# A change to a kernel

A Trainium2 kernel in raw Bass. Each change is traced through the code before it is run; then its result is given, and at the end why.

## The inputs

The reference program's inputs, by name, type and shape:

~~~text
L0_attn_x: float32 [32, 256, 128]
L0_attn_w_qkv: float32 [384, 128]
L0_attn_b_qkv: float32 [384]
L0_attn_w1_write: float32 [64, 128]
L0_attn_w2_write: float32 [64, 128]
L0_attn_w1_read: float32 [64, 128]
L0_attn_w2_read: float32 [64, 128]
L0_attn_w_out: float32 [128, 128]
L0_attn_b_out: float32 [128]
L0_attn_decay_logits: float32 [16]
L0_attn_bias_scale: float32 [16]
L0_ffn_Wg: float32 [128, 8]
L0_ffn_W1: float32 [8, 128, 256]
L0_ffn_W2: float32 [8, 128, 256]
L0_ffn_W3: float32 [8, 256, 128]
L0_c: float32 [32, 128]
L0_wmod: float32 [128, 768]
~~~

## The kernel

This version passes the check below. Parts that the changes do not touch are left out, as marked.

~~~python
import concourse.bass as bass
from concourse import mybir
from contextlib import ExitStack
fp32 = mybir.dt.float32
f32r = mybir.dt.float32r
bf16 = mybir.dt.bfloat16
i32 = mybir.dt.int32
u32 = mybir.dt.uint32
ALU = mybir.AluOpType
ACT = mybir.ActivationFunctionType
AX = mybir.AxisListType
P = 128
NB, T, D = 32, 256, 128
H, DH, PD = 16, 8, 4
NT = T // P
E, HF = 8, 256
NS, NM, NR = 6, 14, 6
COMP_K = ((0, 3, 0), (3, 2, 1), (5, 1, 2))
COMP_Q = ((0, 3, 0), (3, 2, 0), (5, 1, 0))
CAP = NB * T + P
ROW = D + 2
TILES = 136
RING = 8
XROWS = E * CAP + 8 * P
YROWS = 2 * NB * T + 16 * P
NV = NM + NR
RAW0 = NS * NM
TOP = NS * NV
SCALE = float(DH) ** -0.5
EPS = 1e-5
MASK = -1e30
class Signal:
    def __init__(self, sem, per):
        self.sem, self.per = sem, per
def wait(eng, signal, batch, k=None):
    value = batch * signal.per + (signal.per if k is None else k)
    if not isinstance(value, int) or value > 0:
        eng.wait_ge(signal.sem, value)
# ... lines 39 to 52 stand in the diff
    return slice(start, start + count) if isinstance(start, int) else bass.ds(start, count)
def one(batch):
    return span(batch, 1)
def live(batch):
    return not isinstance(batch, int) or 0 <= batch < NB
def before(n, b):
    bank, m = JOBS[n][3], n
    while True:
        m -= 1
        if m < 0:
            m, b = len(JOBS) - 1, b - 1
        if JOBS[m][3] == bank and live(b + JOBS[m][2]):
            return JOBS[m][1], b + JOBS[m][2]
        if isinstance(b, int) and b < -5:
            return None
def iterations(engine, body):
    for b in range(-4, 4):
        body(b, b % 2)
    with engine.Fori(2, NB // 2 - 2) as i:
        body(i * 2, 0)
        body(i * 2 + 1, 1)
# ... lines 74 to 80 stand in the diff
        def sb(stack, name, shape, dt=fp32):
            return stack.enter_context(nc.sbuf_tensor(name, shape, dt))
        held = []
        def sem(name):
            held.append(nc.alloc_semaphore(name=name))
            return held[-1]
        def release(mark):
            with nc.Block() as block:
                @block.gpsimd
                def _(pool):
                    nc.clear_and_free_semaphores(held[mark:])
            del held[mark:]
        def signal(name, per=1):
            return Signal(sem(name), per)
        x_all = sb(whole, "x_all", [P, NB * NT * D])
        run = sb(whole, "run", [P, E], bf16)
        onesb = sb(whole, "onesb", [P, P], bf16)
        ecol = sb(whole, "ecol", [P, E])
        tile_no = sb(whole, "tile_no", [1, TILES])
        pads = sb(whole, "pads", [P, 16, ROW])
        xg = nc.dram_tensor("xg", (XROWS, ROW), fp32).ap()
        yab = nc.dram_tensor("yab", (YROWS, D), fp32).ap()
        kq_rows = [nc.dram_tensor(f"kq_rows{n}", (2, TOP, H, T), bf16).ap() for n in range(2)]
        mod_rows = nc.dram_tensor("mod_rows", (NB, 3 * D), fp32).ap()
        mod = sb(whole, "mod", [P, 6, NB])
        ident = sb(whole, "ident", [P, P])
        mod_stored, zeros_stored = sem("mod_stored"), sem("zeros_stored")
        attention = whole.enter_context(ExitStack())
        a = lambda name, shape, dt=fp32: sb(attention, name, shape, dt)
        w_proj = a("w_proj", [P, 640])
        w_outT = a("w_outT", [P, P])
# ... lines 112 to 132 left out
def setup(nc, stack, sem, sb, v):
    x, mod, ident = v["x"], v["mod"], v["ident"]
    w_proj, decay = v["w_proj"], v["decay"]
    with stack:
# ... lines 137 to 165 left out
        with nc.Block() as block:
# ... lines 167 to 177 left out
            def _(pool):
# ... lines 179 to 217 left out
                for n in range(2):
                    for kq, half in ((0, 1), (1, 0)):
                        main = v["kq_rows"][n][kq, 0:RAW0].rearrange("(s r) h t -> r h s t", s=NS)[DH:NM]
# ... lines 221 to 331 left out
def attend(nc, whole, stack, sb, sem, signal, v):
# ... lines 333 to 337 left out
    with stack.enter_context(ExitStack()):
# ... lines 339 to 360 left out
        st1 = a("st1", [P, NT, 6]); mv1 = a("mv1", [P, NT, 2]); ve1 = a("ve1", [P, NT]); rs1 = a("rs1", [P, NT])
        st2 = a("st2", [P, NT, 6]); mv2 = a("mv2", [P, NT, 2]); ve2 = a("ve2", [P, NT]); rs2 = a("rs2", [P, NT])
        xhat = a("xhat", [P, NT, D])
# ... lines 364 to 375 left out
        attnT = a("attnT", [P, T])
# ... lines 377 to 391 left out
        ready = {j: signal("ready_" + j) for _, j, _, _ in JOBS}
        used = {j: signal("used_" + j) for _, j, _, _ in JOBS}
        sp_settled, dve_settled, pool_settled, init = sem("sp_settled"), sem("dve_settled"), sem("pool_settled"), sem("init")
        stats, var, rstd, normed = signal("stats", 2), signal("var"), signal("rstd"), signal("normed")
        stats2, var2, rstd2, normed2 = signal("stats2", 2), signal("var2"), signal("rstd2"), signal("normed2")
        norm_step, norm_step2 = signal("norm_step", 2), signal("norm_step2", 3)
# ... lines 398 to 403 left out
        rows_loaded = [signal(f"rows_loaded{n}", 48) for n in range(2)]
        pre_ready, maxed = signal("pre_ready", 8), signal("maxed", 8)
# ... lines 406 to 428 left out
        with nc.Block() as block:
            @block.sync
            def _(sp):
                def hold(signal, batch, k=None):
                    wait(sp, signal, batch, k)
                    settle(sp, sp_settled)
                def mod_rows(jb, par):
                    hold(staged, jb - 2)
                    sp.dma_start(mod_row[par][:].rearrange("p m d -> p (m d)"),
                                 v["mod_rows"][one(jb), 0:2 * D].broadcast_to([P, 2 * D])).then_inc(mod_loaded[par].sem, 16)
                def slots(par, kq, rows):
                    if rows == "raw":
                        return kq_rows[par][kq, RAW0:TOP].rearrange("(s r) h t -> (r h) s t", s=NS)
                    main = kq_rows[par][kq, 0:RAW0].rearrange("(s r) h t -> r h s t", s=NS)
                    main = main[0:DH] if rows == "dims" else main[DH:NM]
                    return main.rearrange("r h s t -> (r h) s t")
                def spread(dst, parts, kq, done):
                    for s0, count, part in COMP_K if kq == 0 else COMP_Q:
                        src = parts[:, part:part + 1].broadcast_to([parts.shape[0], count, parts.shape[2]]) if kq == 0 else parts[:, 0:count]
                        sp.dma_start(dst[:, s0:s0 + count], src).then_inc(done, 16)
                def store_dims(jb, par):
                    hold(dim_low, jb)
                    for kq in range(2):
                        spread(slots(par, kq, "dims"), dim_part[:, :, kq], kq, dims_stored.sem)
                def store_lines(jb, par):
                    hold(line_low, jb)
                    for kq in range(2):
                        half = slice(kq * P, kq * P + P)
                        spread(slots(par, kq, "raw"), line_part[:, :, kq * T:(kq + 1) * T], kq, lines_stored.sem)
                        spread(slots(par, kq, "decayed")[:, :, half], line_part[:, :, 2 * T + kq * P:2 * T + (kq + 1) * P], kq, lines_stored.sem)
                def load_rows(jb, par, half):
                    heads = slice(8 * half, 8 * half + 8)
                    hold(dims_stored, jb)
                    hold(lines_stored, jb)
                    hold(sc_ready, jb - 2, 4 * half + 4)
                    hold(inc_ready, jb - 2, 4 * half + 4)
                    hold(pre_ready, jb - 2, 4 * half + 4)
                    done = rows_loaded[half].sem
                    sp.dma_start(KT[par][0:TOP, heads, :], kq_rows[par][0, :, heads, :]).then_inc(done, 16)
                    sp.dma_start(QF[par][0:RAW0, heads, :], kq_rows[par][1, 0:RAW0, heads, :]).then_inc(done, 16)
                    sp.dma_start(QI[par][RAW0:TOP, heads, :], kq_rows[par][1, RAW0:TOP, heads, :]).then_inc(done, 16)
                def load_peaks(jb, par, half):
                    hold(used[f"max{half}"], jb)
                    sp.dma_start(QF[par][TOP:TOP + 3, 8 * half:8 * half + 8, :], peakT[half][:]).then_inc(peak_loaded[half].sem, 16)
                def body(b, par):
                    if live(b + 1):
                        load_rows(b + 1, 1 - par, 1)
                    if live(b):
                        load_peaks(b, par, 1)
                    if live(b + 2):
                        store_lines(b + 2, par)
                        load_rows(b + 2, par, 0)
                    if live(b + 1):
                        load_peaks(b + 1, 1 - par, 0)
                    if live(b - 1):
                        mod_rows(b - 1, 1 - par)
                    if live(b + 3):
                        store_dims(b + 3, 1 - par)
                sp.wait_ge(v["mod_stored"], 16)
                sp.wait_ge(v["zeros_stored"], 16 * 4)
                sp.wait_ge(init, 2)
                iterations(sp, body)
            @block.tensor
            def _(pe):
                def incidences(b, par, p):
                    if p % 4 == 0:
                        wait(pe, rows_loaded[p // 4], b)
                    wait(pe, weighed, b, p)
                    for n in range(2):
                        h = 2 * p + n
                        for t in range(NT):
                            blk = slice(t * P, (t + 1) * P)
                            last = nc.tensor.matmul(inc[:, n, t, :], KT[par][:, h, blk], QI[par][:, h, blk],
                                                    start=True, stop=True)
                    last.then_inc(inc_ready.sem, 1)
                def scores(b, par, p):
                    wait(pe, exped, b, p)
                    if p % 4 == 0:
                        wait(pe, peak_loaded[p // 4], b)
                    for n in range(2):
                        h = 2 * p + n
                        nc.tensor.matmul(sc[:, n, 0:T], KT[par][:, h, 0:P], QF[par][:, h, :], start=True, stop=False)
                        nc.tensor.matmul(sc[:, n, T:3 * P], KT[par][:, h, P:T], QF[par][:, h, P:T], start=False, stop=False)
                        last = nc.tensor.matmul(diagonal(sc, n), causal[:], identb[:].unsqueeze(1).broadcast_to([P, 2, P]),
                                                start=False, stop=True)
                    last.then_inc(sc_ready.sem, 1)
                def prescores(b, par, p):
                    if p % 4 == 0:
                        wait(pe, rows_loaded[p // 4], b)
                    wait(pe, maxed, b, p)
                    for n in range(2):
                        h = 2 * p + n
                        nc.tensor.matmul(pre[:, n, 0:P], QF[par][0:TOP, h, 0:P], KT[par][0:TOP, h, 0:P], start=True, stop=False)
                        nc.tensor.matmul(pre[:, n, P:3 * P], QF[par][0:TOP, h, P:T], KT[par][0:TOP, h, :], start=False, stop=False)
                        last = nc.tensor.matmul(diagonal(pre, n), identb[:], causal[:].unsqueeze(1).broadcast_to([P, 2, P]),
                                                start=False, stop=True)
                    last.then_inc(pre_ready.sem, 1)
                def values_out(b, par, p):
                    if p == 0:
                        wait(pe, used["v"], b)
                    if p % 4 == 0:
# ... lines 530 to 539 left out
                def job(n, b, par):
# ... lines 541 to 547 left out
                    if name == "norm":
                        wait(pe, normed, jb)
                        for t in range(NT):
                            last = nc.tensor.transpose(B[:, t * P:(t + 1) * P], xhat[:, t, :], ident[:])
                    elif name == "kq":
                        wait(pe, used["norm"], jb)
# ... lines 554 to 556 left out
                    elif name[:-1] == "line" and name != "lineT":
                        t = int(name[-1])
                        wait(pe, used["norm"], jb)
                        nc.tensor.matmul(B[:, 64:256], hT[par][:, 1 + t * P:1 + (t + 1) * P], w_proj[:, 448:640], start=True, stop=True)
                        last = nc.tensor.matmul(B[:, 0:64], hT[par][:, t * P:(t + 1) * P], w_proj[:, 384:448], start=True, stop=True)
                    elif name == "lineT":
# ... lines 563 to 566 left out
                    elif name == "v":
                        wait(pe, used["norm"], jb)
# ... lines 569 to 583 left out
                    elif name == "attnT":
                        wait(pe, used["head1"], jb)
                        for t in range(NT):
                            last = nc.tensor.transpose(B[:, t * P:(t + 1) * P], attn[:, t, :], ident[:])
                    elif name == "out":
                        wait(pe, used["attnT"], jb)
                        last = nc.tensor.matmul(B[:, 0:T], w_outT[:], attnT[:], start=True, stop=True)
                    elif name == "res":
                        wait(pe, used["out"], jb)
                        for t in range(NT):
                            last = nc.tensor.transpose(B[:, t * P:(t + 1) * P], yT[:, t * P:(t + 1) * P], ident[:])
                    elif name == "norm2":
                        wait(pe, staged, jb)
                        for t in range(NT):
                            last = nc.tensor.transpose(B[:, t * P:(t + 1) * P], stage[par][:, t, 0, 0:D], ident[:])
                    elif name == "rank":
                        wait(pe, hot_added, jb)
                        wait(pe, run_added, jb - 1)
                        nc.tensor.matmul(B[:, 0:NT * E], trib[:], hot_sum[:].rearrange("p t e -> p (t e)"),
                                         start=True, stop=False)
                        nc.tensor.matmul(B[:, E:2 * E], onesb[:], hot_sum[:, 0, :], start=False, stop=False)
                        last = nc.tensor.matmul(B[:, 0:NT * E].rearrange("p (t e) -> p t e", t=NT), onesb[:],
                                                run[:].unsqueeze(1).broadcast_to([P, NT, E]), start=False, stop=True)
                    elif name == "route":
                        wait(pe, used["norm2"], jb)
                        for t in range(NT):
                            last = nc.tensor.matmul(B[:, t * E:(t + 1) * E], h2T[:, t * P:(t + 1) * P], v["wg_sb"][:],
                                                    start=True, stop=True)
                    last.then_inc(ready[name].sem, 1)
                def body(b, par):
                    for p in range(8):
                        if p == 0 and live(b) and not live(b - 1):
                            incidences(b, par, 0)
                        if live(b):
                            scores(b, par, p)
                        if p < 7 and live(b):
                            incidences(b, par, p + 1)
                        if p == 7 and live(b) and live(b + 1):
                            incidences(b + 1, 1 - par, 0)
                        small = [n for n, (slot, name, off, bk) in enumerate(JOBS) if slot == p]
                        for n in small[:1]:
# ... lines 625 to 631 stand in the diff
                            values_out(b, par, p - 1)
                        if p == 0 and live(b - 1):
                            values_out(b - 1, 1 - par, 7)
                        for n in small[2:]:
                            job(n, b, par)
                pe.wait_ge(init, 2)
                iterations(pe, body)
            @block.vector
            def _(dve):
                def body(b, par):
                    for p in range(8):
                        if p == 0 and live(b) and not live(b - 1):
                            weigh(b, 0)
                        if live(b):
                            wait(dve, sc_ready, b, p + 1)
                            wait(dve, weighed, b, p + 1)
                            diag = sc[:, :, 0:512].rearrange("p n (t k) -> p n t k", t=2)[:, :, :, 0:P]
                            nc.vector.tensor_tensor(diag, diag, tt[p % 2][:], ALU.add).then_inc(added.sem, 1)
                        if p < 7 and live(b):
                            weigh(b, p + 1)
                        if p == 7 and live(b) and live(b + 1):
                            weigh(b + 1, 0)
                        pb, pp = prescore(b, p)
                        if live(pb):
                            half, i = pp // 4, 2 * (pp % 4)
                            wait(dve, pre_ready, pb, pp + 1)
                            nc.vector.reduce_max(peak[half][:, i:i + 2, :],
                                                 pre[:, :, 0:3 * P].rearrange("p n (g k) -> p n g k", g=3), AX.X)\
                              .then_inc(maxed.sem, 1)
                            if pp % 4 == 3:
                                split_peaks(pb, half)
                        extras(b, par, p)
                def weigh(b, p):
                    wait(dve, inc_ready, b, p + 1)
                    wait(dve, added, b, p - 1)
                    nc.vector.tensor_tensor(
                        tt[p % 2][:], inc[:], decay[:, 2 * p:2 * p + 2, :].unsqueeze(2).broadcast_to([P, 2, NT, P]),
                        ALU.mult).then_inc(weighed.sem, 1)
                def split_peaks(jb, half):
                    wait(dve, maxed, jb, 4 * half + 4)
                    q = peak_q[:].rearrange("p t h -> p h t")
                    nc.vector.tensor_tensor(q, peak[half][:, :, 0:2], peak[half][:, :, 0:3:2], ALU.max).then_inc(peak_step.sem, 1)
                    wait(dve, peak_step, jb, 4 * half + 1)
                    wait(dve, ready[f"max{half}"], jb - 1)
                    part = peak_part[half]
                    nc.vector.tensor_scalar(part[:, :, 0, :], peak_q[:], -1.0, None, ALU.mult).then_inc(peak_step.sem, 1)
                    wait(dve, peak_step, jb, 4 * half + 2)
                    nc.vector.scalar_tensor_tensor(out=peak_rest[:, 0], in0=peak_q[:], scalar=-1.0, in1=part[:, :, 0, :],
                                                   op0=ALU.mult, op1=ALU.subtract).then_inc(peak_step.sem, 1)
                    wait(dve, peak_step, jb, 4 * half + 3)
                    nc.vector.tensor_copy(part[:, :, 1, :], peak_rest[:, 0]).then_inc(peak_step.sem, 1)
                    wait(dve, peak_step, jb, 4 * half + 4)
                    nc.vector.tensor_tensor(part[:, :, 2, :], peak_rest[:, 0], part[:, :, 1, :], ALU.subtract).then_inc(peak_split.sem, 1)
                def first_stats(jb):
                    wait(dve, normed, jb - 1)
                    settle(dve, dve_settled)
                    for t in range(NT):
                        nc.vector.bn_stats(st1[:, t, :], x_all[:, span(jb * T + t * D, D)]).then_inc(stats.sem, 1)
                    wait(dve, stats, jb, 2)
                    wait(dve, rstd, jb - 1)
                    settle(dve, dve_settled)
                    for t in range(NT):
# ... lines 694 to 700 stand in the diff
                        wait(dve, used["route"], jb)
                        settle(dve, dve_settled)
                        for t in range(NT):
                            last = nc.vector.max(top[:, t, :], lg[:, t, :])
                        last.then_inc(route_step.sem, 1)
                        wait(dve, route_step, jb, 1)
                        settle(dve, dve_settled)
                        for t in range(NT):
                            last = nc.vector.max_index(topi[:, t, :], top[:, t, :], lg[:, t, :])
                        last.then_inc(route_step.sem, 1)
                        wait(dve, gap_exp, jb - 1)
                        nc.vector.tensor_tensor(gap[:], top[:, :, 1], top[:, :, 0], ALU.subtract).then_inc(gapped.sem, 1)
                        wait(dve, route_step, jb, 2)
                        nc.vector.tensor_copy(topf[:], topi[:]).then_inc(route_step.sem, 1)
                    if p == 1 and live(b - 1):
                        heads_norm(b - 1, 1)
                    if p == 1 and live(b - 3):
                        jb = b - 3
                        wait(dve, route_step, jb, 3)
                        nc.vector.tensor_tensor(
                            hot[:], v["iota8"][:].unsqueeze(1).unsqueeze(1).broadcast_to([P, NT, 2, E]),
                            topf[:, :, 0:2].unsqueeze(3).broadcast_to([P, NT, 2, E]), ALU.is_equal)\
                          .then_inc(route_step.sem, 1)
                        wait(dve, route_step, jb, 4)
                        wait(dve, run_added, jb - 1)
                        wait(dve, ready["rank"], jb - 1)
                        nc.vector.tensor_tensor(hot_sum[:], hot[:, :, 0, :], hot[:, :, 1, :], ALU.add)\
                          .then_inc(hot_added.sem, 1)
                    if p == 3 and live(b - 3):
                        jb, mine = b - 3, stage[1 - par]
                        wait(dve, ready["rank"], jb)
                        B = bank[BANK["rank"]]
                        nc.vector.tensor_tensor(slot_at[:], B[:, 0:NT * E].rearrange("p (t e) -> p t e", t=NT),
                                                v["ebase"][:].unsqueeze(1).broadcast_to([P, NT, E]), ALU.add)\
                          .then_inc(used["rank"].sem, 1)
                        wait(dve, hot_added, jb)
                        nc.vector.tensor_tensor(run[:], run[:], hot_sum[:, 0, :], ALU.add).then_inc(route_step.sem, 1)
                        wait(dve, used["rank"], jb)
                        nc.vector.tensor_tensor(slot_pick[:], hot[:],
                                                slot_at[:].unsqueeze(2).broadcast_to([P, NT, 2, E]), ALU.mult)\
                          .then_inc(route_step.sem, 1)
                        wait(dve, route_step, jb, 5)
                        nc.vector.tensor_tensor(run[:], run[:], hot_sum[:, 1, :], ALU.add).then_inc(run_added.sem, 1)
                        wait(dve, route_step, jb, 6)
                        nc.vector.reduce_sum(slot_f[:].rearrange("p t k -> p (t k)"),
                                             slot_pick[:].rearrange("p t k e -> p (t k) e"), AX.X)\
                          .then_inc(route_step.sem, 1)
                        wait(dve, gap_exp, jb)
                        nc.vector.tensor_scalar(eg1[:], egap[:], 1.0, None, ALU.add).then_inc(route_step.sem, 1)
                        wait(dve, route_step, jb, 7)
                        wait(dve, scattered, jb - 1)
                        nc.vector.tensor_copy(slot_i[:], slot_f[:]).then_inc(slots_ready.sem, 1)
                        wait(dve, route_step, jb, 8)
                        nc.vector.reciprocal(mine[:, :, 0, D + 1], eg1[:]).then_inc(route_step.sem, 1)
                        wait(dve, route_step, jb, 9)
                        nc.vector.tensor_tensor(mine[:, :, 1, D + 1], mine[:, :, 0, D + 1], egap[:], ALU.mult)\
                          .then_inc(probs.sem, 1)
                    if p == 6 and live(b):
                        heads_norm(b, 0)
                    if p == 6 and live(b - 1):
                        jb = b - 1
                        wait(dve, ready["res"], jb)
                        xs = x_all[:, span(jb * T, T)]
                        nc.vector.tensor_tensor(xs, bank[BANK["res"]][:, 0:T], xs, ALU.add).then_inc(used["res"].sem, 1)
                        wait(dve, used["res"], jb)
                        wait(dve, normed2, jb - 1)
                        settle(dve, dve_settled)
                        for t in range(NT):
                            nc.vector.bn_stats(st2[:, t, :], x_all[:, span(jb * T + t * D, D)]).then_inc(stats2.sem, 1)
                        wait(dve, stats2, jb, 2)
                        wait(dve, rstd2, jb - 1)
                        settle(dve, dve_settled)
# ... lines 773 to 779 stand in the diff
                        nc.vector.reduce_sum(norm_sq[:], square[:].rearrange("p k c h -> p k h c"), AX.X).then_inc(sums.sem, 1)
                        wait(dve, sums, jb)
                        wait(dve, logged, jb - 1)
                        nc.vector.tensor_scalar(norm_half[:], norm_sq[:], 1e-24, -0.5, ALU.max, ALU.mult)
                        nc.vector.tensor_scalar(norm_sq[:], norm_sq[:], 1e-24, None, ALU.max).then_inc(clamped.sem, 1)
                    if p == 7 and live(b - 2):
                        jb = b - 2
                        wait(dve, ready["route"], jb)
                        wait(dve, route_step, jb - 1, 2)
                        B = bank[BANK["route"]]
                        nc.vector.tensor_copy(lg[:], B[:, 0:NT * E].rearrange("p (t e) -> p t e", t=NT))\
                          .then_inc(used["route"].sem, 1)
                def heads_norm(jb, half):
                    wait(dve, ready[f"head{half}"], jb)
                    wait(dve, used[f"head{1 - half}"], jb if half else jb - 1)
                    B = bank[BANK[f"head{half}"]][:, :].rearrange("p (t q r) -> p t q r", t=NT, r=32)
                    nc.vector.reciprocal(rden[:], B[:, :, :, DH]).then_inc(recip.sem, 1)
                    wait(dve, recip, jb, half + 1)
                    if half == 0:
                        wait(dve, ready["attnT"], jb - 1)
                    nc.vector.tensor_tensor(
                        attn[:, :, 64 * half:64 * half + 64].rearrange("p t (q d) -> p t q d", d=DH), B[:, :, :, 0:DH],
                        rden[:].unsqueeze(3).broadcast_to([P, NT, 8, DH]), ALU.mult).then_inc(used[f"head{half}"].sem, 1)
                nc.vector.memset(three_halves[:], 1.5)
                for n in range(2):
                    nc.vector.memset(QF[n][:], 0.0)
                    nc.vector.memset(QI[n][:], 0.0)
                    nc.vector.memset(KT[n][96:P], 1.0)
                    nc.vector.memset(VP[n][:], 0.0)
                    last = nc.vector.memset(hT[n][:, 0:1], 0.0)
                last.then_inc(init, 1)
# ... lines 811 to 817 left out
            def _(act):
                def evacuate(name, jb, par):
                    B = bank[BANK[name]]
                    wait(act, ready[name], jb)
                    done = used[name].sem
                    if name == "norm":
                        wait(act, ready["v"], jb - 2)
                        nc.scalar.activation(hT[par][:, 1:T + 1], B[:, 0:T], ACT.Identity, bias=mod[:, 0, one(jb)],
                                             scale=mod[:, 1, one(jb)]).then_inc(done, 1)
                    elif name == "kq":
# ... lines 828 to 832 left out
                        wait(act, used["kq"], jb)
                        wait(act, dims_stored, jb - 1)
                        nc.scalar.activation(dim_part[:, 0], dim_val[:], ACT.Copy).then_inc(dim_high.sem, 1)
                    elif name == "lineT":
# ... lines 837 to 850 left out
                        nc.scalar.activation(peakT[half][:], B[0:24, 0:T], ACT.Copy).then_inc(done, 1)
                    elif name == "attnT":
                        nc.scalar.activation(attnT[:], B[:, 0:T], ACT.Copy).then_inc(done, 1)
                    elif name == "out":
                        wait(act, ready["res"], jb - 1)
                        nc.scalar.activation(yT[:], B[:, 0:T], ACT.Identity, bias=v["gate_bias"][:, one(jb)],
                                             scale=mod[:, 2, one(jb)]).then_inc(done, 1)
                    elif name == "norm2":
                        wait(act, ready["route"], jb - 1)
                        nc.scalar.activation(h2T[:], B[:, 0:T], ACT.Copy).then_inc(done, 1)
                def exponentials(b, p):
                    wait(act, added, b, p + 1)
                    wait(act, pv_ready, b, p - 1)
                    nc.scalar.activation(PT[p % 2][:], sc[:, :, 0:3 * P], ACT.Exp).then_inc(exped.sem, 1)
                def heads_out(jb, half):
                    wait(act, pv_ready, jb, 4 * half + 4)
                    wait(act, ready[f"head{1 - half}"], jb if half else jb - 1)
                    nc.scalar.activation(headT[:], pv[:, :, :].rearrange("p q t -> p (q t)"),
                                         ACT.Copy).then_inc(head_out.sem, 1)
                def body(b, par):
                    for p in range(8):
                        if live(b):
                            exponentials(b, p)
                        small = [(name, off) for slot, name, off, bk in JOBS if slot == p and live(b + off)]
                        for name, off in small:
                            if name[:-1] != "head" and name not in ("res", "route", "rank"):
                                evacuate(name, b + off, (par + off) % 2)
                        if p == 0 and live(b - 1):
                            heads_out(b - 1, 1)
                        if p == 4 and live(b):
                            heads_out(b, 0)
# ... lines 882 to 899 stand in the diff
                            wait(act, newton_step, b + 2)
                            nc.scalar.activation(root[:], norm_ln[:], ACT.Exp, scale=-0.5).then_inc(rooted.sem, 1)
                        if p == 2 and live(b - 3):
                            wait(act, gapped, b - 3)
                            wait(act, probs, b - 4)
                            nc.scalar.activation(egap[:], gap[:], ACT.Exp).then_inc(gap_exp.sem, 1)
                act.wait_ge(init, 2)
                iterations(act, body)
            @block.gpsimd
# ... lines 909 to 941 stand in the diff
                    nc.gpsimd.tensor_scalar(ve[:], mv[:, :, 1], EPS, None, ALU.add).then_inc(stepped.sem, 1)
                    wait(pool, stepped, jb, 1)
                    wait(pool, last_read, jb - 1)
                    nc.gpsimd.tensor_tensor(rs[:], ve[:], v["neg_half"][:], ALU.pow).then_inc(done.sem, 1)
                def normalise(jb, rstd, mv, rs, xhat, stepped, done, read):
                    each = [P, NT, D]
                    wait(pool, read, jb - 1)
                    nc.gpsimd.tensor_tensor(xhat[:], x_all[:, span(jb * T, T)].rearrange("p (t d) -> p t d", t=NT),
                                            mv[:, :, 0:1].broadcast_to(each), ALU.subtract).then_inc(stepped.sem, 1)
                    wait(pool, rstd, jb)
                    wait(pool, stepped, jb, 2)
                    nc.gpsimd.tensor_tensor(xhat[:], xhat[:], rs[:].unsqueeze(2).broadcast_to(each), ALU.mult)\
                      .then_inc(done.sem, 1)
                def modulate(jb, par):
                    each = [P, NT, D]
                    wait(pool, normed2, jb)
                    wait(pool, mod_loaded[par], jb, 16 - 8 * par)
                    nc.gpsimd.tensor_tensor(xhat2[:], xhat2[:], mod_row[par][:, 1:2, :].broadcast_to(each), ALU.mult)\
                      .then_inc(norm_step2.sem, 1)
                    wait(pool, scattered, jb - 2)
                    wait(pool, ready["norm2"], jb - 2)
                    nc.gpsimd.tensor_copy(stage[par][:, :, :, D].bitcast(i32), v["ids"][:, one(jb)].rearrange("p b t k -> p (b t) k"))
                    wait(pool, norm_step2, jb, 3)
                    nc.gpsimd.tensor_tensor(stage[par][:, :, :, 0:D], xhat2[:].unsqueeze(2).broadcast_to([P, NT, 2, D]),
                                            mod_row[par][:, 0:1, :].unsqueeze(1).broadcast_to([P, NT, 2, D]), ALU.add)\
                      .then_inc(staged.sem, 1)
                def scatter(jb, par):
                    wait(pool, staged, jb)
                    wait(pool, slots_ready, jb)
                    wait(pool, probs, jb)
                    settle(pool, pool_settled)
# ... lines 973 to 977 left out
                def crosses(jb):
                    wait(pool, used["line1"], jb)
                    wait(pool, crossed, jb - 1)
                    settle(pool, pool_settled)
                    for n in range(2):
                        k2 = slice(NT * n, NT * n + NT)
                        p1 = lines[:, n].rearrange("p t (i h) -> p t i h", h=H)
                        p2 = lines[:, 2 + n].rearrange("p t (j h) -> p t j h", h=H)
                        for t in range(NT):
                            last = nc.gpsimd.tensor_tensor(
                                outer[:, NT * n + t].rearrange("p (i j) h -> p i j h", i=PD),
                                p1[:, t].unsqueeze(2).broadcast_to([P, PD, PD, H]), p2[:, t].unsqueeze(1).broadcast_to([P, PD, PD, H]),
                                ALU.mult)
                    last.then_inc(outered.sem, 1)
                    wait(pool, outered, jb)
                    wait(pool, squares, jb - 1)
                    wait(pool, line_turn, jb - 1)
                    by_kind = outer[:].rearrange("p (k t) f h -> p k t f h", k=2)
                    nc.gpsimd.tensor_tensor(cross_first, by_kind[:, :, :, 1:4, :], by_kind[:, :, :, 4:13:4, :], ALU.subtract)
                    for r, (f0, f1) in enumerate(((11, 14), (13, 7), (6, 9))):
                        last = nc.gpsimd.tensor_tensor(cross_last[:, :, :, r, :], by_kind[:, :, :, f0, :], by_kind[:, :, :, f1, :], ALU.subtract)
                    last.then_inc(crossed.sem, 1)
                def line_values(jb):
                    wait(pool, rooted, jb)
                    a0, a1 = newton
                    nc.gpsimd.tensor_tensor(a0[:], root[:], root[:], ALU.mult).then_inc(newton_step.sem, 1)
                    wait(pool, newton_step, jb, 1)
                    nc.gpsimd.tensor_tensor(a1[:], a0[:], norm_half[:], ALU.mult).then_inc(newton_step.sem, 1)
                    wait(pool, newton_step, jb, 2)
                    nc.gpsimd.tensor_tensor(a0[:], a1[:], three_halves[:].unsqueeze(2).broadcast_to([P, KT2, H]), ALU.add)\
                      .then_inc(newton_step.sem, 1)
                    wait(pool, newton_step, jb, 3)
                    nc.gpsimd.tensor_tensor(a1[:], a0[:], root[:], ALU.mult).then_inc(newton_step.sem, 1)
                    wait(pool, newton_step, jb, 4)
                    nc.gpsimd.tensor_tensor(a0[:], a1[:], v["line_scale"][:], ALU.mult).then_inc(newton_step.sem, 1)
                    wait(pool, newton_step, jb, 5)
                    wait(pool, ready["lineT"], jb - 1)
                    nc.gpsimd.tensor_tensor(line_tok[:].rearrange("p (k t) r h -> p k t r h", k=2),
                                            cross_all.rearrange("p k t (r h) -> p k t r h", h=H),
                                            a0[:].rearrange("p (k t) h -> p k t h", k=2).unsqueeze(3).broadcast_to([P, 2, NT, 6, H]), ALU.mult)\
                      .then_inc(line_turn.sem, 1)
                def decayed(jb):
                    wait(pool, used["lineT"], jb)
                    nc.gpsimd.tensor_tensor(
                        line_val[:, 2 * T:3 * T].rearrange("p (n k) -> p n k", n=2),
                        line_val[:, 0:2 * T].rearrange("p (n k) -> p n k", n=4)[:, 0:4:3, :],
                        v["line_decay"][:], ALU.mult).then_inc(line_decayed.sem, 1)
# ... lines 1025 to 1311 left out
~~~

## The check

Each version is built for the chip and then run in the instruction-level simulator with its race detector on. The run must end, and the outputs must be finite and agree with the reference within bounds. A version can fail by a data race, a semaphore race, a deadlock, NaN or inf, wrong values, a read of memory that it has not written, or a refusal by the build. The simulator fills memory that was never written with NaN and refuses most reads of bytes that still belong to an earlier tile. The race detector takes semaphore waits and drains, with what follows from them, as order. Queue order serves between TensorE's matmuls and transposes, except in the row-tile case below; on another engine it does not order a compute instruction's write after an earlier compute instruction's read, whatever the distance. It also counts as data races, when nothing orders them, two engines on one PSUM bank and 32-partition quadrant, reads included; two matmuls from different row tiles of one tiling mode into one bank and quadrant; and two Pool instructions in which different Q7 cores both read or both write the same 16 partitions, the cores being counted from each operand's start partition. A wait on an engine's compute instruction covers its earlier compute instructions. Most reads of SBUF or PSUM bytes last written under another tensor's name are refused, padding included.

## Change 1, to the kernel above

~~~diff
--- before.py
+++ after.py
@@ -39,14 +39,14 @@
 def settle(eng, settled):
     eng.sem_inc(settled, 1)
 JOBS = [
-    (0, "v", 1, 0),
-    (1, "max1", 0, 0), (1, "head1", -1, 1),
-    (2, "norm", 3, 0), (2, "rank", -3, 1), (2, "lineT", 2, 0),
-    (3, "line0", 3, 0), (3, "attnT", -1, 1), (3, "norm2", -2, 0),
-    (4, "line1", 3, 0), (4, "out", -1, 1),
-    (5, "max0", 1, 1), (5, "kq", 3, 0), (5, "head0", 0, 1),
-    (6, "res", -1, 0),
-    (7, "route", -2, 0),
+    (0, "v", 1, 1), (0, "norm", 3, 0),
+    (1, "line0", 3, 0), (1, "head1", -1, 1),
+    (2, "max1", 0, 0), (2, "rank", -3, 1), (2, "line1", 3, 0),
+    (3, "kq", 3, 0), (3, "attnT", -1, 1), (3, "norm2", -2, 0),
+    (4, "out", -1, 1),
+    (5, "head0", 0, 1),
+    (6, "max0", 1, 1), (6, "res", -1, 0),
+    (7, "lineT", 3, 1), (7, "route", -2, 0),
 ]
 BANK = {name: bank for _, name, _, bank in JOBS}
 def span(start, count):
@@ -74,7 +74,7 @@
     for b in range(NB - 4, NB + 4):
         body(b, b % 2)
 def prescore(b, p):
-    return (b, p + 7) if p < 1 else (b + 1, p - 1)
+    return (b, p + 6) if p < 2 else (b + 1, p - 2)
 def build(nc, x, w_qkv, b_qkv, w1_write, w2_write, w1_read, w2_read, w_out, b_out,
           decay_logits, bias_scale, Wg, W1, W2, W3, c, wmod, out):
     with ExitStack() as whole:
@@ -462,7 +462,7 @@
                     hold(lines_stored, jb)
                     hold(sc_ready, jb - 2, 4 * half + 4)
                     hold(inc_ready, jb - 2, 4 * half + 4)
-                    hold(pre_ready, jb - 2, 4 * half + 4)
+                    hold(pre_ready, jb - 1, 4 * half + 1)
                     done = rows_loaded[half].sem
                     sp.dma_start(KT[par][0:TOP, heads, :], kq_rows[par][0, :, heads, :]).then_inc(done, 16)
                     sp.dma_start(QF[par][0:RAW0, heads, :], kq_rows[par][1, 0:RAW0, heads, :]).then_inc(done, 16)
@@ -491,8 +491,6 @@
             @block.tensor
             def _(pe):
                 def incidences(b, par, p):
-                    if p % 4 == 0:
-                        wait(pe, rows_loaded[p // 4], b)
                     wait(pe, weighed, b, p)
                     for n in range(2):
                         h = 2 * p + n
@@ -625,7 +623,7 @@
                             job(n, b, par)
                         pb, pp = prescore(b, p)
                         if live(pb):
-                            prescores(pb, par if p < 1 else 1 - par, pp)
+                            prescores(pb, par if p < 2 else 1 - par, pp)
                         for n in small[1:2]:
                             job(n, b, par)
                         if p > 0 and live(b):
@@ -694,7 +692,7 @@
                         last = nc.vector.bn_aggr(mv1[:, t, :], st1[:, t, :])
                     last.then_inc(var.sem, 1)
                 def extras(b, par, p):
-                    if p == 3 and live(b + 4):
+                    if p == 5 and live(b + 4):
                         first_stats(b + 4)
                     if p == 0 and live(b - 3):
                         jb = b - 3
@@ -755,7 +753,7 @@
                         wait(dve, route_step, jb, 9)
                         nc.vector.tensor_tensor(mine[:, :, 1, D + 1], mine[:, :, 0, D + 1], egap[:], ALU.mult)\
                           .then_inc(probs.sem, 1)
-                    if p == 6 and live(b):
+                    if p == 5 and live(b):
                         heads_norm(b, 0)
                     if p == 6 and live(b - 1):
                         jb = b - 1
@@ -773,7 +771,7 @@
                         for t in range(NT):
                             last = nc.vector.bn_aggr(mv2[:, t, :], st2[:, t, :])
                         last.then_inc(var2.sem, 1)
-                    if p == 7 and live(b + 3):
+                    if p == 4 and live(b + 3):
                         jb = b + 3
                         wait(dve, squares, jb)
                         wait(dve, newton_step, jb - 1)
@@ -882,18 +880,18 @@
                         if p == 6 and live(b + 3):
                             wait(act, dim_rested, b + 3)
                             nc.scalar.activation(dim_part[:, 1], dim_rest[:], ACT.Copy).then_inc(dim_mid.sem, 1)
-                        if p == 2 and live(b + 2):
+                        if p == 0 and live(b + 2):
                             wait(act, line_decayed, b + 2)
                             wait(act, lines_stored, b + 1)
                             nc.scalar.activation(line_part[:, 0, :], line_val[:], ACT.Copy).then_inc(line_high.sem, 1)
-                        if p == 3 and live(b + 2):
+                        if p == 2 and live(b + 2):
                             wait(act, line_rested, b + 2)
                             nc.scalar.activation(line_part[:, 1, :], line_rest[:], ACT.Copy).then_inc(line_mid.sem, 1)
-                        if p == 6 and live(b + 3):
+                        if p == 4 and live(b + 3):
                             wait(act, crossed, b + 3)
                             wait(act, sums, b + 2)
                             nc.scalar.activation(square[:].rearrange("p (k t) r h -> p k t (r h)", k=2), cross_all, ACT.Square).then_inc(squares.sem, 1)
-                        if p == 7 and live(b + 3):
+                        if p == 5 and live(b + 3):
                             wait(act, clamped, b + 3)
                             nc.scalar.activation(norm_ln[:], norm_sq[:], ACT.Ln).then_inc(logged.sem, 1)
                             wait(act, logged, b + 3)
@@ -909,33 +907,33 @@
             def _(pool):
                 def body(b, par):
                     for p in range(8):
-                        if p == 5 and live(b + 4):
-                            inverse_std(b + 4, var, mv1, ve1, norm_step, rs1, rstd, normed)
-                            normalise(b + 4, rstd, mv1, rs1, xhat, norm_step, normed, ready["norm"])
                         if p == 0 and live(b + 2):
-                            line_values(b + 2)
+                            decayed(b + 2)
                         if p == 0 and live(b - 2):
                             inverse_std(b - 2, var2, mv2, ve2, norm_step2, rs2, rstd2, normed2)
                             normalise(b - 2, rstd2, mv2, rs2, xhat2, norm_step2, normed2, staged)
                             modulate(b - 2, par)
-                        if p == 2 and live(b + 2):
-                            decayed(b + 2)
-                        if p == 2 and live(b + 2):
+                        if p == 1 and live(b + 2):
                             wait(pool, line_high, b + 2)
                             nc.gpsimd.tensor_tensor(line_rest[:], line_val[:], line_part[:, 0, :], ALU.subtract).then_inc(line_rested.sem, 1)
-                        if p == 3 and live(b + 2):
+                        if p == 2 and live(b + 2):
                             wait(pool, line_mid, b + 2)
                             nc.gpsimd.tensor_tensor(line_part[:, 2, :], line_rest[:], line_part[:, 1, :], ALU.subtract).then_inc(line_low.sem, 1)
+                        if p == 3 and live(b + 3):
+                            crosses(b + 3)
                         if p == 4 and live(b - 3):
                             scatter(b - 3, 1 - par)
                         if p == 5 and live(b + 3):
-                            crosses(b + 3)
-                        if p == 6 and live(b + 3):
                             wait(pool, dim_high, b + 3)
                             nc.gpsimd.tensor_tensor(dim_rest[:], dim_val[:], dim_part[:, 0], ALU.subtract).then_inc(dim_rested.sem, 1)
+                        if p == 6 and live(b + 3):
+                            line_values(b + 3)
                         if p == 7 and live(b + 3):
                             wait(pool, dim_mid, b + 3)
                             nc.gpsimd.tensor_tensor(dim_part[:, 2], dim_rest[:], dim_part[:, 1], ALU.subtract).then_inc(dim_low.sem, 1)
+                        if p == 7 and live(b + 4):
+                            inverse_std(b + 4, var, mv1, ve1, norm_step, rs1, rstd, normed)
+                            normalise(b + 4, rstd, mv1, rs1, xhat, norm_step, normed, ready["norm"])
                 def inverse_std(jb, var, mv, ve, stepped, rs, done, last_read):
                     wait(pool, var, jb)
                     settle(pool, pool_settled)
~~~

### Trace

1. Hunks in order.
 - JOBS: new slots, banks and offsets. "v" goes to bank 1, "norm" to slot 0, line0/line1/kq to slots 1/2/3, max1 to 2, max0 to 6, lineT to slot 7 offset 3 on bank 1.
 - `prescore`: lag of two slots instead of one. The PE parity test follows it (`p < 2`).
 - `load_rows`: `pre_ready, jb - 1, 4 * half + 1` replaces `jb - 2, 4 * half + 4`.
 - `incidences`: loses its `rows_loaded` wait.
 - DVE: first_stats at p=5, heads_norm(b,0) at p=5, norm sums at p=4.
 - ACT: line_high at p=0, line_mid at 2, squares at 4, logarithm and root at 5.
 - Pool: decayed at 0, line_rest at 1, line_low at 2, crosses at 3, dim_rest at 5, line_values(b+3) at 6, dim_low then the first normalisation at 7.

2. Can incidences read rows not yet loaded? `prescores` keeps `wait(pe, rows_loaded[p // 4], b)`. prescores(b+1,0) is issued in body b at p=2 and incidences(b+1,0) at p=7. prescores(b,4) is issued in body b-1 at p=6 and incidences(b,4) in body b at p=3. The first batch has prescores(0,0..5) in body -1 and incidences(0,0) in body 0. PE waits in order, so both halves are covered.

3. Can load_rows overwrite a KT or QF buffer still being read? load_rows(b+2,0) holds sc_ready and inc_ready of b at 4, and pre_ready at 8(b+1)+1, which also lies past all 8b+8 prescores of batch b. For half 1, pre_ready of batch b at 5 comes from body b-1, p=6. Both precede the load that needs them, and the next reader is a later prescore, so there is no cycle here.

4. Banks. Bank 0 now runs norm, line0, max1, line1, kq, norm2, res, route. Bank 1 runs v, head1, rank, attnT, out, head0, max0, lineT. `before` walks this list, and PE issues jobs in the same order (`small[:1]`, `small[1:2]`, `small[2:]`). The line in `job` that waits on its result is left out. Each predecessor's consumer is at or before the successor's slot: head1 is used by DVE at p=1 and rank is at 2; rank is used at p=3 and attnT is at 3; head0 is used at p=5 and max0 is at 6. No cycle appears.

5. Does norm at slot 0 damage hT? norm(b+3) shares parity with v(b+1). Its evacuation has `wait(act, ready["v"], jb - 2)`, that is v(b+1), issued just before it. normed(b+3) comes from Pool at p=7 of body b-1. The chain closes.

6. Line chain in body b: line1(b+3) at 2, crosses at 3, squares at 4, sums at DVE 4, logarithm and root at ACT 5, line_values at Pool 6, lineT at 7; then decayed at 0 of the next body, line_high at 0, line_rest at 1, line_mid at 2 and line_low at 2. Each step waits on the preceding one. Write after read on `line_rest` within Pool: line_high(b+2) waited for `lines_stored` of b+1, whose store held line_low(b+1). On `line_val`, line_turn(b+3) is a Pool instruction after line_rest(b+2), so lineT's evacuation is behind that read.

7. Who still reads kq_rows when store_dims writes it? SP in body b issues `load_rows(b + 1, 1 - par, 1)` first and `store_dims(b + 3, 1 - par)` last. Both address kq_rows[1 - par]. The load reads `kq_rows[par][0, :, heads, :]`, all rows for heads 8 to 15, and q rows 0:RAW0. The store spreads into the "dims" rows for all heads. These bytes overlap. store_dims has one hold, `hold(dim_low, jb)`. The Trainium skill's DMA page says that DMAs on one queue are not ordered by it and that the completion semaphore is the means. So dim_low(b+3) must imply rows_loaded[1] for b+1.

8. Before the change: kq(b+3) was the second job of slot 5, issued after prescores(b+1,4) at p=5, whose p%4==0 wait is rows_loaded[1] for b+1. Hence kq ready, dim_high, dim_rested, dim_mid and dim_low all carried the load's completion. After: kq(b+3) is the first job of slot 3, while prescores(b+1,4) moves to p=6. That carrier is gone.

9. Is there another carrier into dim_low(b+3)? Pool at p=7 waits dim_mid (ACT p=6); before it come line_values at p=6 (from ACT p=5) and dim_rest (from ACT p=3). ACT at p=6 before dim_mid has exponentials(b,6), from sc_ready(b,7), and the evacuation of max0(b+1). On PE at p=6 both scores(b,6) and max0, as `small[:1]`, come before prescores(b+1,4). DVE's inputs to these are the add at p=6 and, at p=5, split_peaks and heads_norm(b,0), none past that prescore. So none has passed rows_loaded[1] for b+1.

10. SP's own holds between the two: load_peaks(b,1) holds max1 of b; load_rows(b+2,0) holds sc_ready and inc_ready of b at 4 and pre_ready of b+1 at 1, a prescore that waited only on rows_loaded[0]; load_peaks(b+1,0) holds max0 of b+1, before the fourth prescore as shown; mod_rows(b-1) holds staged of b-3. None covers half 1 of b+1.

11. Trips: body -1 has load_rows(0,par 0,half 1) and store_dims(2,par 0), with prescores(0,4) at p=6 and kq(2) at slot 3. Body 10 has load_rows(11,…,1) against store_dims(13). The last is body 28, load 29 against store 31. The gap exists on every trip with both live. Half 0 is safe, since prescores(b+1,0) at p=2 precedes kq at p=3. The left-out kq evacuation lines could in principle hold an extra wait, but nothing printed there names rows_loaded.

12. Weighing. No deadlock or unwritten read was found, and in time the load probably finishes long before the store, so values would likely survive. The detector takes only semaphore waits and drains as order, and the DRAM read of kq_rows by the half-1 load is unordered with the dims store two batches later. The forecast is a data race, met as early as body -1.

Verdict before the run: it fails with a data race (chance of passing: 9 in 100).

### Result

The version passed the check. It also gave the right result on a Trainium2 chip.

## Why change 1 passed

A near version failed with a semaphore race:

~~~text
SemaphoreRace: SP (I-378) increments semaphore 169:rows_loaded1 from 48 to 64 and is not ordered after PE (I-1009)'s wait for it >= 48, which can be met by SP (I-333) (incremented it to 16), SP (I-334) (incremented it to 32), SP (I-335) (incremented it to 48) and also by SP (I-334) (incremented it to 32), SP (I-335) (incremented it to 48) and this update: on hardware the wait may pass after either.
~~~

From that version to this one:

~~~diff
--- before.py
+++ after.py
@@ -463,5 +463,5 @@
                     hold(sc_ready, jb - 2, 4 * half + 4)
                     hold(inc_ready, jb - 2, 4 * half + 4)
-                    hold(pre_ready, jb - 2, 4 * half + 4)
+                    hold(pre_ready, jb - 1, 4 * half + 1)
                     done = rows_loaded[half].sem
                     sp.dma_start(KT[par][0:TOP, heads, :], kq_rows[par][0, :, heads, :]).then_inc(done, 16)
@@ -492,6 +492,4 @@
             def _(pe):
                 def incidences(b, par, p):
-                    if p % 4 == 0:
-                        wait(pe, rows_loaded[p // 4], b)
                     wait(pe, weighed, b, p)
                     for n in range(2):
@@ -756,5 +754,5 @@
                         nc.vector.tensor_tensor(mine[:, :, 1, D + 1], mine[:, :, 0, D + 1], egap[:], ALU.mult)\
                           .then_inc(probs.sem, 1)
-                    if p == 6 and live(b):
+                    if p == 5 and live(b):
                         heads_norm(b, 0)
                     if p == 6 and live(b - 1):
~~~

The easiest place to break was the count on rows_loaded[1]. In the near version load_rows held `hold(pre_ready, jb - 2, 4 * half + 4)`. For batch 1, half 1, that is -8 + 8 = 0, which `wait` skips. The message shows the result: I-378 takes the semaphore from 48 to 64 and is not ordered after PE's wait for 48 (I-1009).

Two PE places in that version waited for 48: prescores(0,4) and incidences(0,4). The message does not say which one I-1009 is. The kernel above has the same hold and the same incidences wait, and it passed; there prescores(0,4) came before kq(2), whose dim_low SP held in store_dims(2) before this load. Moving kq and prescores cut that path, so I-1009 is likely the wait in prescores(0,4).

Now `hold(pre_ready, jb - 1, 4 * half + 1)` waits for 5, which prescores(0,4) produces after its own wait. The incidences wait is gone. pre_ready at 5 does not come after it, though the kernel above passed with that wait under the old hold. It is unneeded: prescores(0,4) runs in body -1 at p=6 and incidences(0,4) in body 0 at p=3, and PE issues in order. Half 0 works alike with count 1.

The DRAM pair in the forecast is closed too, likely by `hold(lines_stored, jb)`. Between load_rows(b+1,half 1) and store_dims(b+3), SP waits for the later stores of lines b+2. The Trainium skill's DMA page says a later completed descriptor on an engine's queue means earlier ones have finished reading, and 96 partitions use all 16 engines. That the checker credits this is inferred.

The trace in hindsight. Step 10 went wrong. It lists the holds of load_rows(b+2,0) as sc_ready, inc_ready and pre_ready, leaving out `hold(dims_stored, jb)` and `hold(lines_stored, jb)`.

store_lines(b+2) is issued after load_rows(b+1,half 1), and its completion is awaited before store_dims(b+3). Its rows, `"(s r) h t -> (r h) s t"` with NR = 6 and H = 16, make 96 partitions.

Step 7 took only half of the skill's rule: an earlier write may be unfinished, but an earlier read is finished once a later descriptor of that engine and queue completes. The hazard here is a write after a read. Steps 9 and 11 looked only for a direct rows_loaded carrier, so "The gap exists on every trip" is false. In body -1, batch 1 lines intervene; in body 28, batch 30 lines do. Step 12's "unordered" falls with them; it also dropped the check's words "with what follows from them".

Step 3 read the new hold as protection of KT and QF alone. No step counted rows_loaded[1] itself, where 48 must be waited for before the next 16 are added.

To carry over. When a load moves against waits on its completion semaphore, check that its next increment is held behind every wait on the previous count, or behind the increments which that wait counted. Before calling a DMA write after a DMA read unordered, list every hold on the issuing queue between them, and the engines that the awaited DMA uses.
